# A change to a kernel

A Trainium2 kernel in raw Bass for eight cores. Each change is traced through the code before it is run; then its result is given, and at the end why.

## The inputs

From the reference program:

~~~python
kernel_name = 'mk_prb_d1_jaxref_r8_5e906a'
~~~

The reference program's inputs, by name, type and shape, before any split over the cores:

~~~text
L0_attn_x: float32 [2, 1024, 512]
L0_attn_Wq: float32 [512, 16, 32]
L0_attn_bq: float32 [16, 32]
L0_attn_Wk: float32 [512, 16, 8]
L0_attn_bk: float32 [16, 8]
L0_attn_Wv: float32 [512, 16, 8]
L0_attn_bv: float32 [16, 8]
L0_ffn_w1: float32 [1792, 512]
L0_ffn_w1_scale: float32 [14, 4]
L0_ffn_w3: float32 [1792, 512]
L0_ffn_w3_scale: float32 [14, 4]
L0_ffn_w2: float32 [512, 1792]
L0_ffn_w2_scale: float32 [4, 14]
~~~

## The kernel

This version passes the check below.

~~~python
from contextlib import ExitStack
import concourse.bass as bass
from concourse import mybir
F32 = mybir.dt.float32
BF16 = mybir.dt.bfloat16
F32R = mybir.dt.float32r
ALU = mybir.AluOpType
ACT = mybir.ActivationFunctionType
AX = mybir.AxisListType
CORES = 8
P = 128
EPS = 1e-5
WARM_UP, WARM_UP_MORE = 10, 4
GATE, UP, DOWN = 0, 1, 2
def fused_block(nc: bass.Bass, x, scales, biases, wq, wkv_all, first_gate, first_up, gu_all, dn_all, out):
    T, E = x.shape
    NBLK = dn_all.shape[0]
    MATS = 3
    KB = E // P
    TILES = T // P
    DH = wkv_all.shape[3]
    REP = wq.shape[2] // DH
    HKV = 8
    D = DH // HKV
    SCALES = MATS * KB
    BANK = 512
    QKV = 3 * DH
    GU_RING, DN_RING, H_RING = 4, 4, 4
    LAST = NBLK - 1
    BIAS_LO = 32
    BY_MATRIX = 4
    assert TILES == 2 and T <= BANK and DH == P and DH * REP == E == BANK and TILES * 2 * DH <= BANK
    assert NBLK * SCALES <= BANK and NBLK == 14 and biases.shape == (REP, QKV)
    EXP_STEP = 8
    STEADY = 4
    SCALE_AT = {n: [n + 3] for n in range(4, EXP_STEP)} | {n: [n + 2] for n in range(EXP_STEP + 1, NBLK - 2)}
    SPLIT_AT = {n: [n + 2] for n in range(4, NBLK - 2)}
    DN_AT = {n: [n - 1] for n in range(4, NBLK - 3)} | {NBLK - 3: [NBLK - 4, NBLK - 3], NBLK - 2: [NBLK - 2, LAST]}
    DN_SCALED_BY_DVE = [0, 1, EXP_STEP]
    DOWN_AT = {n: [n - 2] for n in range(2, NBLK)}
    LN_STEPS = ["stats0", "moments0", "less_mean0", "stats1", "moments1", "half", "guess", "square", "newton", "rstd"]
    VALUES_READ = 10
    x_tiles = x.rearrange("(t p) e -> t p e", p=P)
    out_tiles = out.rearrange("(t p) e -> t p e", p=P)
    def upto(blocks, n):
        return sum(b <= n for b in blocks)
    def gu_count(n, m):
        return 2 * n + m + 1 if n < BY_MATRIX else BY_MATRIX + n + 1
    def hi_count(n, m):
        return gu_count(n, m) - 1
    with ExitStack() as ctx:
        def sb(name, shape, dt=F32):
            return ctx.enter_context(nc.sbuf_tensor(name, shape, dt))
        def ps(name, shape):
            return ctx.enter_context(nc.psum_tensor(name, shape, F32))
        def sem(name):
            return ctx.enter_context(nc.semaphore(name))
        acc = sb("acc", [P, TILES, E])
        xn = sb("xn", [P, TILES, E])
        xT_hi = sb("xT_hi", [P, KB, T], F32R)
        xT_lo = sb("xT_lo", [P, KB, T], F32R)
        w_raw = sb("w_raw", [P, NBLK, MATS, E])
        gu_hi = sb("gu_hi", [P, GU_RING, 2, E], F32R)
        gu_lo = sb("gu_lo", [P, GU_RING, 2, E], F32R)
        dn_hi = sb("dn_hi", [P, DN_RING, E], F32R)
        dn_lo = sb("dn_lo", [P, DN_RING, E], F32R)
        gate = sb("gate", [P, H_RING, T])
        h_hi = sb("h_hi", [P, H_RING, T], F32R)
        h_lo = sb("h_lo", [P, H_RING, T], F32R)
        wq_raw = sb("wq_raw", [P, KB, DH * REP])
        wq_sum = sb("wq_sum", [P, KB, DH])
        wkv = sb("wkv", [P, KB, 2, DH])
        wqkv_hi = sb("wqkv_hi", [P, KB, 3, DH], F32R)
        wqkv_lo = sb("wqkv_lo", [P, KB, 3, DH], F32R)
        scale_row = sb("scale_row", [P, NBLK * SCALES])
        bias_raw = sb("bias_raw", [BIAS_LO + REP, QKV])
        bias_parts = sb("bias_parts", [BIAS_LO + REP, QKV], F32R)
        scale = sb("scale", [P, NBLK, SCALES])
        warm_up = sb("warm_up", [P, BANK], BF16)
        ident = sb("ident", [P, P])
        ones = sb("ones", [P, P])
        ones_r = sb("ones_r", [BIAS_LO + REP, P], F32R)
        query = sb("query", [P, TILES, DH])
        scores = sb("scores", [P, TILES, D, D])
        top = sb("top", [P, TILES, D])
        total = sb("total", [P, TILES, D])
        att_out = sb("att_out", [P, TILES, DH])
        stats = sb("stats", [P, TILES, 6])
        mean_var = sb("mean_var", [P, TILES, 2])
        less_mean = sb("less_mean", [P, 1])
        half, std, guess, square, newton, rstd = (
            sb(s, [P, TILES]) for s in ("half", "std", "guess", "square", "newton", "rstd"))
        eps = sb("eps", [P, 1])
        warm = sb("warm", [P, 2])
        products = wq_raw[:].rearrange("p kb n -> p (kb n)")
        ps_g = ps("ps_g", [P, 2, BANK])
        ps_u = ps("ps_u", [P, 2, BANK])
        ps_y = ps("ps_y", [P, TILES, BANK])
        ps_kv = ps("ps_kv", [P, TILES, 2 * DH])
        ps_scale = ps("ps_scale", [P, BANK])
        KB_HALVES = (slice(0, KB // 2), slice(KB // 2, KB))
        COL_HALVES = (slice(0, E // 2), slice(E // 2, E))
        x_turned = [b.rearrange("p (kb t) -> p kb t", t=T) for b in (ps_y[:, 0], ps_u[:, 1])]
        scale_ps = ps_scale[:, 0:NBLK * SCALES].rearrange("p (n s) -> p n s", n=NBLK)
        OUT_PIECES = [(0, slice(0, E), ps_y[:, 0]), (1, slice(0, E // 2), ps_kv[:, 0, 0:E // 2]),
                      (1, slice(E // 2, E), ps_scale[:, 0:E // 2])]
        x_in = [sem(f"x_in{t}") for t in range(TILES)]
        gu_in = [sem(f"gu_in{n}") for n in range(NBLK)]
        dn_in = [sem(f"dn_in{n}") for n in range(NBLK)]
        up0_in, scales_in, bias_in, wkv_in, wq_in, stored = (
            sem(s) for s in ("up0_in", "scales_in", "bias_in", "wkv_in", "wq_in", "stored"))
        bias_cleared, warm_up_set, eps_set, ones_set, row_cleared, ident_set, ln_ops, sqrt_done, centred, xn_act_done, xn_dve_done, t_done = (
            sem(s) for s in ("bias_cleared", "warm_up_set", "eps_set", "ones_set", "row_cleared", "ident_set", "ln_ops", "sqrt_done", "centred",
                             "xn_act_done", "xn_dve_done", "t_done"))
        xhi_done, xlo_done, ones_r_set, bias_hi_done, bias_lo_done = (
            sem(s) for s in ("xhi_done", "xlo_done", "ones_r_set", "bias_hi_done", "bias_lo_done"))
        scale_spread, scale_copied = (sem(s) for s in ("scale_spread", "scale_copied"))
        gu_scaled, gate0_hi_done, gu_hi_done, gu_lo_done = (
            sem(s) for s in ("gu_scaled", "gate0_hi_done", "gu_hi_done", "gu_lo_done"))
        dn_scaled_dve, dn_scaled_act, dn_hi_done, dn_lo_done = (
            sem(s) for s in ("dn_scaled_dve", "dn_scaled_act", "dn_hi_done", "dn_lo_done"))
        wkv_hi_done, wkv_lo_done, wq_summed, wq_hi_done, wq_lo_done = (
            sem(s) for s in ("wkv_hi_done", "wkv_lo_done", "wq_summed", "wq_hi_done", "wq_lo_done"))
        g_done, u_done, silu_done, prod_done, hhi_done, hlo_done, y_done, tile_done, most_added, acc_done = (
            sem(s) for s in ("g_done", "u_done", "silu_done", "prod_done", "hhi_done", "hlo_done", "y_done", "tile_done",
                             "most_added", "acc_done"))
        qkv_done, query_moved, kv_moved, att_ops, exp_ready, exp_done = (
            sem(s) for s in ("qkv_done", "query_moved", "kv_moved", "att_ops", "exp_ready", "exp_done"))
        block = ctx.enter_context(nc.Block())
        def by_kb(w):
            return w.rearrange("p (kb n) -> p kb n", kb=KB)
        def scale_operand(scales_of_block, first, count):
            return scales_of_block[:, first:first + count].unsqueeze(2).broadcast_to([P, count, P])
        @block.sync
        def _(sp):
            def load_gate_up(n):
                sp.dma_start(w_raw[:, n, GATE:UP + 1], gu_all[n - 1]).then_inc(gu_in[n], 16)
            def load_down(n):
                sp.dma_start(w_raw[:, n, DOWN], dn_all[n]).then_inc(dn_in[n], 16)
            for t in range(TILES):
                sp.dma_start(acc[:, t], x_tiles[t]).then_inc(x_in[t], 16)
            sp.dma_start(w_raw[:, 0, GATE], first_gate).then_inc(gu_in[0], 16)
            sp.dma_start(w_raw[:, 0, UP], first_up).then_inc(up0_in, 16)
            load_gate_up(1)
            load_gate_up(2)
            load_down(0)
            load_gate_up(3)
            load_down(1)
            sp.dma_start(wkv[:], wkv_all).then_inc(wkv_in, 16)
            sp.dma_start(wq_raw[:], wq).then_inc(wq_in, 16)
            for n in range(4, NBLK):
                load_gate_up(n)
                load_down(n - 2)
            load_down(LAST - 1)
            load_down(LAST)
            for i, (t, cols, _) in enumerate(OUT_PIECES):
                sp.wait_ge(acc_done, i + 1)
                sp.dma_start(out_tiles[t][:, cols], acc[:, t, cols]).then_inc(stored, 16)
            sp.wait_ge(stored, 16 * len(OUT_PIECES))
        @block.tensor
        def _(pe):
            def warm(count):
                for _i in range(count):
                    pe.matmul(ps_g[:, 0, :], warm_up[:, 0:P], warm_up[:], start=True, stop=True)
            def transpose_half(half):
                for t in (1, 0):
                    if t:
                        pe.wait_ge(xn_dve_done, half + 1)
                    else:
                        pe.wait_ge(xn_act_done, half + 1)
                    for i in range(KB // 2):
                        kb = KB_HALVES[half].start + i
                        last = pe.transpose(x_turned[half][:, i, t * P:(t + 1) * P], xn[:, t, kb * P:(kb + 1) * P], ident[:])
                last.then_inc(t_done, 1)
            def spread_scales():
                pe.wait_ge(scales_in, 16)
                pe.wait_ge(ones_set, 1)
                pe.matmul(ps_scale[:, 0:NBLK * SCALES], ones[:], scale_row[:], start=True, stop=True
                          ).then_inc(scale_spread, 1)
            def keys_values_queries_of(t):
                return ps_g[:, 1, 0:QKV] if t else ps_kv[:].rearrange("p t n -> p (t n)")[:, 0:QKV]
            def spread_biases(t):
                pe.matmul(keys_values_queries_of(t), ones_r[:], bias_parts[:], start=True, stop=False)
            def keys_values_queries(t):
                cols = slice(t * P, (t + 1) * P)
                to = keys_values_queries_of(t)
                parts = [(kb, a, w) for a, w in ((xT_hi, wqkv_hi), (xT_lo, wqkv_hi), (xT_hi, wqkv_lo)) for kb in range(KB)]
                for i, (kb, a, w) in enumerate(parts):
                    if i == 0:
                        pe.wait_ge(wkv_hi_done, 1)
                        pe.wait_ge(wq_hi_done, 1)
                    if i == 2 * KB:
                        pe.wait_ge(wkv_lo_done, 1)
                        pe.wait_ge(wq_lo_done, 1)
                    last = pe.matmul(to, a[:, kb, cols], w[:, kb].rearrange("p m n -> p (m n)"), start=False,
                                     stop=(i == len(parts) - 1))
                last.then_inc(qkv_done, 1)
            def first_gate_up():
                for w, xt, m, first, final in ((gu_hi, xT_hi, GATE, True, False), (gu_hi, xT_hi, UP, True, False),
                                               (gu_lo, xT_hi, GATE, False, False), (gu_hi, xT_lo, GATE, False, True),
                                               (gu_hi, xT_lo, UP, False, False), (gu_lo, xT_hi, UP, False, True)):
                    ps_m, done = (ps_g, g_done) if m == GATE else (ps_u, u_done)
                    if first and m == GATE:
                        pe.wait_ge(gate0_hi_done, 1)
                    elif first:
                        pe.wait_ge(bias_lo_done, 1)
                        spread_biases(0)
                        pe.wait_ge(gu_hi_done, hi_count(0, UP))
                    if w is gu_lo:
                        pe.wait_ge(gu_lo_done, gu_count(0, m))
                    if xt is xT_lo and m == GATE:
                        pe.wait_ge(xlo_done, 2)
                    for kb in range(KB):
                        if first and m == GATE:
                            pe.wait_ge(xhi_done, kb // (KB // 2) + 1)
                        last = pe.matmul(ps_m[:, 0, 0:T], w[:, 0, m, kb * P:(kb + 1) * P], xt[:, kb, :],
                                         start=first and kb == 0, stop=final and kb == KB - 1)
                    if final:
                        last.then_inc(done, 1)
            def gate_up(n):
                for m, ps_m, done, freed in ((GATE, ps_g, g_done, silu_done), (UP, ps_u, u_done, hlo_done)):
                    if n >= 2:
                        pe.wait_ge(freed, n - 1)
                    pe.wait_ge(gu_hi_done, hi_count(n, m))
                    parts = [(kb, w, xt) for w, xt in ((gu_hi, xT_hi), (gu_hi, xT_lo), (gu_lo, xT_hi))
                             for kb in range(KB)]
                    for i, (kb, w, xt) in enumerate(parts):
                        if i == 2 * KB:
                            pe.wait_ge(gu_lo_done, gu_count(n, m))
                        last = pe.matmul(ps_m[:, n % 2, 0:T], w[:, n % GU_RING, m, kb * P:(kb + 1) * P], xt[:, kb, :],
                                         start=(i == 0), stop=(i == len(parts) - 1))
                    last.then_inc(done, 1)
            def down_parts(n):
                hi, lo = h_hi[:, n % H_RING], h_lo[:, n % H_RING]
                w_hi, w_lo = dn_hi[:, n % DN_RING], dn_lo[:, n % DN_RING]
                return [(hi, w_hi), (lo, w_hi), (hi, w_lo)]
            def down_tile(n, t, to, cols=slice(0, E), first=False, final=False):
                for i, (h, w) in enumerate(down_parts(n)):
                    if i == 1:
                        pe.wait_ge(hlo_done, n + 1)
                    if i == 2:
                        pe.wait_ge(dn_lo_done, n + 1)
                    last = pe.matmul(to, h[:, t * P:(t + 1) * P], w[:, cols], start=first and i == 0,
                                     stop=final and i == 2)
                return last
            def wait_down(n):
                pe.wait_ge(dn_hi_done, n + 1)
                pe.wait_ge(hhi_done, n + 1)
            def down(n):
                wait_down(n)
                for t in range(TILES):
                    last = down_tile(n, t, ps_y[:, t], first=n == 0, final=n == LAST - 2 and t == 1)
                last.then_inc(y_done, 1)
            def last_downs():
                wait_down(LAST - 1)
                pe.wait_ge(att_ops, VALUES_READ)
                pe.wait_ge(gu_scaled, gu_count(LAST, UP))
                for t, cols, to in OUT_PIECES:
                    down_tile(LAST - 1, t, to, cols, first=t == 1)
                    if t == 0:
                        wait_down(LAST)
                    down_tile(LAST, t, to, cols, final=True).then_inc(tile_done, 1)
            pe.wait_ge(warm_up_set, 1)
            warm(WARM_UP)
            spread_scales()
            warm(WARM_UP_MORE)
            pe.wait_ge(ident_set, 1)
            for half in range(2):
                transpose_half(half)
            first_gate_up()
            for n in range(1, NBLK):
                gate_up(n)
                for earlier in DOWN_AT.get(n, []):
                    down(earlier)
                if n == 3:
                    keys_values_queries(0)
                    pe.wait_ge(silu_done, n + 1)
                    spread_biases(1)
                    keys_values_queries(1)
                if n == 4:
                    pe.wait_ge(kv_moved, 1)
            last_downs()
        @block.scalar
        def _(act):
            def square_roots():
                act.wait_ge(ln_ops, LN_STEPS.index("moments1") + 1)
                nc.scalar.activation(std[:], mean_var[:, :, 1], ACT.Sqrt, bias=eps[:]).then_inc(sqrt_done, 1)
            def centre():
                act.wait_ge(ln_ops, LN_STEPS.index("less_mean0") + 1)
                nc.scalar.activation(xn[:, 0], acc[:, 0], ACT.Identity, bias=less_mean[:]).then_inc(centred, 1)
            def normalize():
                act.wait_ge(centred, 1)
                act.wait_ge(ln_ops, LN_STEPS.index("rstd") + 1)
                for cols in COL_HALVES:
                    nc.scalar.mul(xn[:, 0, cols], xn[:, 0, cols], rstd[:, 0:1]).then_inc(xn_act_done, 1)
            def key_value_weights_hi():
                act.wait_ge(wkv_in, 16)
                nc.scalar.copy(wqkv_hi[:, :, 0:2], wkv[:]).then_inc(wkv_hi_done, 1)
            def query_weights_hi():
                act.wait_ge(wq_summed, 1)
                nc.scalar.copy(wqkv_hi[:, :, 2], wq_sum[:]).then_inc(wq_hi_done, 1)
            def x_hi(half):
                act.wait_ge(t_done, half + 1)
                nc.scalar.copy(xT_hi[:, KB_HALVES[half]], x_turned[half]).then_inc(xhi_done, 1)
            def copy_scales():
                act.wait_ge(scale_spread, 1)
                nc.scalar.copy(scale[:], scale_ps).then_inc(scale_copied, 1)
            def matrix_hi(n, m):
                act.wait_ge(gu_scaled, gu_count(n, m))
                nc.scalar.copy(gu_hi[:, n, m], w_raw[:, n, m]).then_inc(gu_hi_done, 1)
            def gate_up_hi(n):
                act.wait_ge(gu_scaled, gu_count(n, UP))
                if n >= GU_RING:
                    act.wait_ge(u_done, n - GU_RING + 1)
                nc.scalar.copy(gu_hi[:, n % GU_RING], w_raw[:, n, GATE:UP + 1]).then_inc(gu_hi_done, 1)
            def down_scale(n):
                act.wait_ge(dn_in[n], 16)
                for j in range(KB):
                    w = w_raw[:, n, DOWN, j * P:(j + 1) * P]
                    s = DOWN * KB + j
                    last = nc.scalar.mul(w, w, scale[:, n, s:s + 1])
                last.then_inc(dn_scaled_act, 1)
            def down_hi(n):
                if n not in DN_SCALED_BY_DVE:
                    act.wait_ge(dn_scaled_act, n + 1 - upto(DN_SCALED_BY_DVE, n))
                else:
                    act.wait_ge(dn_scaled_dve, upto(DN_SCALED_BY_DVE, n))
                if n >= DN_RING:
                    act.wait_ge(y_done, n - DN_RING + 1)
                nc.scalar.copy(dn_hi[:, n % DN_RING], w_raw[:, n, DOWN]).then_inc(dn_hi_done, 1)
            def move_queries_keys_values():
                act.wait_ge(qkv_done, TILES)
                both = ps_kv[:].rearrange("p t n -> p (t n)")
                nc.scalar.copy(query[:, 0], both[:, 2 * DH:QKV]).then_inc(query_moved, 1)
                nc.scalar.copy(query[:, 1], ps_g[:, 1, 2 * DH:QKV]).then_inc(query_moved, 1)
                act.wait_ge(query_moved, TILES)
                nc.scalar.copy(ps_kv[:, 1], ps_g[:, 1, 0:2 * DH]).then_inc(kv_moved, 1)
            def silu(n):
                act.wait_ge(g_done, n + 1)
                if n >= H_RING:
                    act.wait_ge(prod_done, n - H_RING + 1)
                nc.scalar.activation(gate[:, n % H_RING], ps_g[:, n % 2, 0:T], ACT.Silu).then_inc(silu_done, 1)
            def hidden_hi(n):
                act.wait_ge(prod_done, n + 1)
                if n >= H_RING:
                    act.wait_ge(y_done, n - H_RING + 1)
                nc.scalar.copy(h_hi[:, n % H_RING], ps_u[:, n % 2, 0:T]).then_inc(hhi_done, 1)
            act.wait_ge(row_cleared, 1)
            act.dma_start(scale_row[0:1, :], scales).then_inc(scales_in, 16)
            act.wait_ge(bias_cleared, 1)
            for row in (0, BIAS_LO):
                act.dma_start(bias_raw[row:row + REP], biases).then_inc(bias_in, 16)
            act.wait_ge(eps_set, 1)
            nc.scalar.activation(warm[:, 0:1], eps[:], ACT.Sqrt, bias=eps[:])
            centre()
            square_roots()
            copy_scales()
            normalize()
            x_hi(0)
            x_hi(1)
            matrix_hi(0, UP)
            nc.scalar.activation(warm[:, 1:2], eps[:], ACT.Silu)
            matrix_hi(1, GATE)
            matrix_hi(1, UP)
            silu(0)
            matrix_hi(2, GATE)
            matrix_hi(2, UP)
            hidden_hi(0)
            down_hi(0)
            silu(1)
            matrix_hi(3, GATE)
            matrix_hi(3, UP)
            hidden_hi(1)
            down_hi(1)
            silu(2)
            key_value_weights_hi()
            hidden_hi(2)
            query_weights_hi()
            silu(3)
            gate_up_hi(4)
            down_scale(2)
            down_hi(2)
            gate_up_hi(5)
            move_queries_keys_values()
            for n in range(STEADY, NBLK):
                silu(n)
                hidden_hi(n - 1)
                if n == EXP_STEP:
                    act.wait_ge(exp_ready, 1)
                    nc.scalar.activation(scores[:], scores[:], ACT.Exp, scale=float(D) ** -0.5).then_inc(exp_done, 1)
                for b in DN_AT.get(n, []):
                    if b not in DN_SCALED_BY_DVE:
                        down_scale(b)
                    down_hi(b)
                for later in SPLIT_AT.get(n, []):
                    gate_up_hi(later)
            hidden_hi(LAST)
        @block.gpsimd
        def _(pool):
            def gate_up_lo(n):
                pool.wait_ge(gu_hi_done, hi_count(n, UP))
                nc.gpsimd.tensor_tensor(gu_lo[:, n % GU_RING], w_raw[:, n, GATE:UP + 1],
                                        gu_hi[:, n % GU_RING].bitcast(F32), ALU.subtract).then_inc(gu_lo_done, 1)
            def down_lo(n):
                pool.wait_ge(dn_hi_done, n + 1)
                nc.gpsimd.tensor_tensor(dn_lo[:, n % DN_RING], w_raw[:, n, DOWN], dn_hi[:, n % DN_RING].bitcast(F32),
                                        ALU.subtract).then_inc(dn_lo_done, 1)
            nc.gpsimd.memset(scale_row[:], 0.0).then_inc(row_cleared, 1)
            nc.gpsimd.memset(bias_raw[:], 0.0).then_inc(bias_cleared, 1)
            nc.gpsimd.memset(eps[:], EPS).then_inc(eps_set, 1)
            nc.gpsimd.memset(ones[:], 1.0).then_inc(ones_set, 1)
            pool.wait_ge(ones_set, 1)
            nc.gpsimd.affine_select(ident[:], ones[:], pattern=[[-1, P]], base=0, channel_multiplier=1,
                                    compare_op=ALU.is_equal, fill=0.0).then_inc(ident_set, 1)
            nc.gpsimd.tensor_copy(ones_r[:], ones[0:BIAS_LO + REP, :]).then_inc(ones_r_set, 1)
            pool.wait_ge(ones_r_set, 1)
            pool.wait_ge(bias_in, 2 * 16)
            nc.gpsimd.tensor_copy(bias_parts[:], bias_raw[:]).then_inc(bias_hi_done, 1)
            pool.wait_ge(bias_hi_done, 1)
            low = bias_parts[BIAS_LO:BIAS_LO + REP]
            nc.gpsimd.tensor_tensor(low, bias_raw[BIAS_LO:BIAS_LO + REP], low.bitcast(F32), ALU.subtract
                                    ).then_inc(bias_lo_done, 1)
            pool.wait_ge(bias_lo_done, 1)
            pool.wait_ge(xn_dve_done, 2)
            pool.wait_ge(gate0_hi_done, 1)
            nc.gpsimd.tensor_tensor(gu_lo[:, 0, GATE], w_raw[:, 0, GATE], gu_hi[:, 0, GATE].bitcast(F32), ALU.subtract
                                    ).then_inc(gu_lo_done, 1)
            for n in range(BY_MATRIX):
                for m in (GATE, UP)[n == 0:]:
                    pool.wait_ge(gu_hi_done, hi_count(n, m))
                    nc.gpsimd.tensor_tensor(gu_lo[:, n, m], w_raw[:, n, m], gu_hi[:, n, m].bitcast(F32), ALU.subtract
                                            ).then_inc(gu_lo_done, 1)
                if n >= 2:
                    down_lo(n - 2)
            pool.wait_ge(wkv_hi_done, 1)
            nc.gpsimd.tensor_tensor(wqkv_lo[:, :, 0:2], wkv[:], wqkv_hi[:, :, 0:2].bitcast(F32), ALU.subtract
                                    ).then_inc(wkv_lo_done, 1)
            gate_up_lo(4)
            down_lo(2)
            gate_up_lo(5)
            for n in range(STEADY, NBLK):
                for b in DN_AT.get(n, []):
                    down_lo(b)
                for later in SPLIT_AT.get(n, []):
                    gate_up_lo(later)
        @block.vector
        def _(dve):
            def layernorm():
                def behind(*steps):
                    dve.wait_ge(ln_ops, max(LN_STEPS.index(step) + 1 for step in steps))
                dve.wait_ge(x_in[0], 16)
                nc.vector.bn_stats(stats[:, 0], acc[:, 0]).then_inc(ln_ops, 1)
                behind("stats0")
                nc.vector.bn_aggr(mean_var[:, 0], stats[:, 0]).then_inc(ln_ops, 1)
                behind("moments0")
                nc.vector.tensor_scalar(less_mean[:], mean_var[:, 0, 0:1], -1.0, None, ALU.mult).then_inc(ln_ops, 1)
                dve.wait_ge(x_in[1], 16)
                nc.vector.bn_stats(stats[:, 1], acc[:, 1]).then_inc(ln_ops, 1)
                behind("stats1")
                nc.vector.bn_aggr(mean_var[:, 1], stats[:, 1]).then_inc(ln_ops, 1)
                behind("moments1")
                nc.vector.tensor_scalar(half[:], mean_var[:, :, 1], EPS, -0.5, ALU.add, ALU.mult).then_inc(ln_ops, 1)
                dve.wait_ge(sqrt_done, 1)
                nc.vector.reciprocal(guess[:], std[:]).then_inc(ln_ops, 1)
                behind("guess")
                nc.vector.tensor_tensor(square[:], guess[:], guess[:], ALU.mult).then_inc(ln_ops, 1)
                behind("half", "square")
                nc.vector.tensor_tensor(newton[:], square[:], half[:], ALU.mult).then_inc(ln_ops, 1)
                behind("newton")
                nc.vector.scalar_tensor_tensor(rstd[:], newton[:], 1.5, guess[:], ALU.add, ALU.mult).then_inc(ln_ops, 1)
            def normalize():
                dve.wait_ge(ln_ops, LN_STEPS.index("rstd") + 1)
                for cols in COL_HALVES:
                    nc.vector.tensor_scalar(xn[:, 1, cols], acc[:, 1, cols], mean_var[:, 1, 0:1], rstd[:, 1:2],
                                            ALU.subtract, ALU.mult).then_inc(xn_dve_done, 1)
            def first_gate_hi():
                dve.wait_ge(gu_scaled, 1)
                nc.vector.tensor_copy(gu_hi[:, 0, GATE], w_raw[:, 0, GATE]).then_inc(gate0_hi_done, 1)
            def x_lo(half):
                dve.wait_ge(xhi_done, half + 1)
                kbs = KB_HALVES[half]
                nc.vector.tensor_tensor(xT_lo[:, kbs], x_turned[half], xT_hi[:, kbs].bitcast(F32), ALU.subtract
                                        ).then_inc(xlo_done, 1)
            def scale_matrix(n, m):
                if m == GATE:
                    dve.wait_ge(gu_in[n], 16)
                elif n == 0:
                    dve.wait_ge(up0_in, 16)
                if n == 0 and m == GATE:
                    dve.wait_ge(scale_copied, 1)
                w = by_kb(w_raw[:, n, m])
                nc.vector.tensor_tensor(w, w, scale_operand(scale_ps[:, n], m * KB, KB), ALU.mult
                                        ).then_inc(gu_scaled, 1)
            def scale_gate_up(n):
                dve.wait_ge(gu_in[n], 16)
                w = w_raw[:, n, GATE:UP + 1].rearrange("p m (kb n) -> p (m kb) n", kb=KB)
                nc.vector.tensor_tensor(w, w, scale_operand(scale_ps[:, n], 0, 2 * KB), ALU.mult).then_inc(gu_scaled, 1)
            def scale_down(n):
                dve.wait_ge(dn_in[n], 16)
                w = by_kb(w_raw[:, n, DOWN])
                nc.vector.tensor_tensor(w, w, scale_operand(scale_ps[:, n], DOWN * KB, KB), ALU.mult
                                        ).then_inc(dn_scaled_dve, 1)
            def hidden_product(n):
                dve.wait_ge(silu_done, n + 1)
                dve.wait_ge(u_done, n + 1)
                up = ps_u[:, n % 2, 0:T]
                nc.vector.tensor_tensor(up, gate[:, n % H_RING], up, ALU.mult).then_inc(prod_done, 1)
            def hidden_lo(n):
                dve.wait_ge(hhi_done, n + 1)
                if n >= H_RING:
                    dve.wait_ge(y_done, n - H_RING + 1)
                nc.vector.tensor_tensor(h_lo[:, n % H_RING], ps_u[:, n % 2, 0:T], h_hi[:, n % H_RING].bitcast(F32),
                                        ALU.subtract).then_inc(hlo_done, 1)
            def sum_query_weights():
                dve.wait_ge(wq_in, 16)
                nc.vector.tensor_reduce(wq_sum[:], wq_raw[:].rearrange("p kb (n r) -> p kb n r", r=REP), AX.X,
                                        ALU.add).then_inc(wq_summed, 1)
            def query_weights_lo():
                dve.wait_ge(wq_hi_done, 1)
                nc.vector.tensor_tensor(wqkv_lo[:, :, 2], wq_sum[:], wqkv_hi[:, :, 2].bitcast(F32), ALU.subtract
                                        ).then_inc(wq_lo_done, 1)
            att = [0]
            def att_op(ins):
                att[0] += 1
                ins.then_inc(att_ops, 1)
            def att_wait():
                dve.wait_ge(att_ops, att[0])
            deh = products.rearrange("p (d e h) -> p d e h", d=D, e=D)
            dhe = products.rearrange("p (d h e) -> p d h e", d=D, h=HKV)
            def key_products(t):
                if t == 0:
                    dve.wait_ge(kv_moved, 1)
                else:
                    att_wait()
                q = query[:, t].rearrange("p (d h) -> p d h", d=D)
                k = ps_kv[:, t, 0:DH].rearrange("p (e h) -> p e h", e=D)
                att_op(nc.vector.tensor_tensor(deh, q.unsqueeze(2).broadcast_to([P, D, D, HKV]),
                                               k.unsqueeze(1).broadcast_to([P, D, D, HKV]), ALU.mult))
            def score_sums(t):
                att_wait()
                att_op(nc.vector.tensor_reduce(scores[:, t], deh, AX.X, ALU.add))
            def subtract_top():
                att_wait()
                att_op(nc.vector.tensor_reduce(top[:], scores[:], AX.X, ALU.max))
                att_wait()
                nc.vector.tensor_tensor(scores[:], scores[:], top[:].unsqueeze(3).broadcast_to([P, TILES, D, D]),
                                        ALU.subtract).then_inc(exp_ready, 1)
            def softmax_total():
                dve.wait_ge(exp_done, 1)
                att_op(nc.vector.tensor_reduce(total[:], scores[:], AX.X, ALU.add))
                att_wait()
                att_op(nc.vector.reciprocal(total[:], total[:]))
            def value_products(t):
                att_wait()
                v = ps_kv[:, t, DH:2 * DH].rearrange("p (e h) -> p h e", e=D)
                att_op(nc.vector.tensor_tensor(dhe, scores[:, t].unsqueeze(2).broadcast_to([P, D, HKV, D]),
                                               v.unsqueeze(1).broadcast_to([P, D, HKV, D]), ALU.mult))
            def value_sums(t):
                att_wait()
                att_op(nc.vector.tensor_reduce(att_out[:, t].rearrange("p (d h) -> p d h", d=D), dhe, AX.X, ALU.add))
            def add_attention():
                att_wait()
                o = att_out[:].rearrange("p t (d h) -> p t d h", d=D)
                att_op(nc.vector.tensor_tensor(o, o, total[:].unsqueeze(3).broadcast_to([P, TILES, D, HKV]), ALU.mult))
                att_wait()
                a = acc[:].rearrange("p t (n r) -> p t n r", r=REP)
                att_op(nc.vector.tensor_tensor(a, a, att_out[:].unsqueeze(3).broadcast_to([P, TILES, DH, REP]),
                                               ALU.add))
            after_step = {
                4: [lambda: score_sums(0)],
                5: [lambda: key_products(1)],
                6: [lambda: score_sums(1)],
                7: [subtract_top],
                8: [softmax_total, lambda: value_products(0)],
                9: [lambda: value_sums(0)],
                10: [lambda: value_products(1)],
                11: [lambda: value_sums(1)],
                12: [add_attention],
            }
            nc.vector.memset(warm_up[:], 0.0).then_inc(warm_up_set, 1)
            layernorm()
            normalize()
            scale_matrix(0, GATE)
            first_gate_hi()
            scale_matrix(0, UP)
            x_lo(0)
            x_lo(1)
            for n, m in ((1, GATE), (1, UP), (2, GATE), (2, UP)):
                scale_matrix(n, m)
            hidden_product(0)
            scale_down(0)
            scale_matrix(3, GATE)
            hidden_lo(0)
            scale_matrix(3, UP)
            scale_down(1)
            hidden_product(1)
            hidden_lo(1)
            hidden_product(2)
            hidden_lo(2)
            sum_query_weights()
            query_weights_lo()
            scale_gate_up(4)
            hidden_product(3)
            scale_gate_up(5)
            scale_gate_up(6)
            key_products(0)
            for n in range(STEADY, NBLK):
                hidden_lo(n - 1)
                hidden_product(n)
                for later in SCALE_AT.get(n, []):
                    scale_gate_up(later)
                for piece in after_step.get(n, []):
                    piece()
                if n == EXP_STEP:
                    scale_down(n)
            hidden_lo(LAST)
            att_wait()
            dve.wait_ge(y_done, LAST - 1)
            nc.vector.tensor_tensor(acc[:, 1], acc[:, 1], ps_y[:, 1], ALU.add).then_inc(most_added, 1)
            for i, (t, cols, summed) in enumerate(OUT_PIECES):
                dve.wait_ge(tile_done, i + 1)
                if i == 1:
                    dve.wait_ge(most_added, 1)
                nc.vector.tensor_tensor(acc[:, t, cols], acc[:, t, cols], summed, ALU.add).then_inc(acc_done, 1)
def kernel(L0_attn_x, L0_attn_Wq, L0_attn_bq, L0_attn_Wk, L0_attn_bk, L0_attn_Wv, L0_attn_bv,
           L0_ffn_w1, L0_ffn_w1_scale, L0_ffn_w3, L0_ffn_w3_scale, L0_ffn_w2, L0_ffn_w2_scale):
    import numpy as np
    import concourse.bacc as bacc
    from concourse.bass_utils import run_bass_kernel_spmd
    def rows_first(w):
        n, k = w.shape
        return w.reshape(n // P, P, k // P, P).transpose(0, 3, 2, 1).reshape(n // P, P, k)
    def k_blocks(w):
        w = np.asarray(w)
        return w.reshape(w.shape[0] // P, P, -1).transpose(1, 0, 2)
    x = np.asarray(L0_attn_x)
    x_parts = x.reshape(CORES, -1, x.shape[-1])
    w1, w3, w2 = (np.asarray(w) for w in (L0_ffn_w1, L0_ffn_w3, L0_ffn_w2))
    inter, dim = w1.shape
    gate_rows, up_rows = rows_first(w1), rows_first(w3)
    scales = np.concatenate([np.asarray(L0_ffn_w1_scale), np.asarray(L0_ffn_w3_scale),
                             np.asarray(L0_ffn_w2_scale).T], axis=1)
    bq, bk, bv = (np.asarray(b).reshape(-1) for b in (L0_attn_bq, L0_attn_bk, L0_attn_bv))
    kv = bk.size
    biases = np.zeros((bq.size // kv, 3 * kv), np.float32)
    biases[0, :2 * kv] = np.concatenate([bk, bv])
    biases[:, 2 * kv:] = bq.reshape(kv, -1).T
    shared = {
        "scales": scales.reshape(1, -1), "biases": biases, "wq": k_blocks(L0_attn_Wq), "wkv_all": np.stack([k_blocks(L0_attn_Wk), k_blocks(L0_attn_Wv)], axis=2),
        "first_gate": gate_rows[0], "first_up": up_rows[0], "gu_all": np.stack([gate_rows[1:], up_rows[1:]], axis=2),
        "dn_all": w2.T.reshape(inter // P, P, dim),
    }
    shared = {name: np.ascontiguousarray(a) for name, a in shared.items()}
    in_maps = [{"x": np.ascontiguousarray(part), **shared} for part in x_parts]
    nc = bacc.Bacc("TRN2", target_bir_lowering=False, num_devices=1)
    args = [nc.dram_tensor(name, a.shape, mybir.dt.from_np(a.dtype), kind="ExternalInput").ap()
            for name, a in in_maps[0].items()]
    out = nc.dram_tensor("out", x_parts[0].shape, F32, kind="ExternalOutput").ap()
    fused_block(nc, *args, out)
    result = run_bass_kernel_spmd(nc, in_maps, core_ids=list(range(CORES)))
    return np.stack([r["out"] for r in result.results]).reshape(x.shape)
~~~

## The check

Each version is built for the chip and then run in the instruction-level simulator with its race detector on. The run must end, and the outputs must be finite and agree with the reference within bounds. A version can fail by a data race, a semaphore race, a deadlock, NaN or inf, wrong values, a read of memory that it has not written, or a refusal by the build. The simulator fills memory that was never written with NaN and refuses most reads of bytes that still belong to an earlier tile.

## Change 1, to the kernel above

~~~diff
--- before.py
+++ after.py
@@ -35,10 +35,10 @@
     STEADY = 4
     SCALE_AT = {n: [n + 3] for n in range(4, EXP_STEP)} | {n: [n + 2] for n in range(EXP_STEP + 1, NBLK - 2)}
     SPLIT_AT = {n: [n + 2] for n in range(4, NBLK - 2)}
-    DN_AT = {n: [n - 1] for n in range(4, NBLK - 3)} | {NBLK - 3: [NBLK - 4, NBLK - 3], NBLK - 2: [NBLK - 2, LAST]}
+    DN_AT = {n: [n - 1] for n in range(4, NBLK - 2)} | {NBLK - 2: [NBLK - 3, NBLK - 2], LAST: [LAST]}
     DN_SCALED_BY_DVE = [0, 1, EXP_STEP]
     DOWN_AT = {n: [n - 2] for n in range(2, NBLK)}
-    LN_STEPS = ["stats0", "moments0", "less_mean0", "stats1", "moments1", "half", "guess", "square", "newton", "rstd"]
+    LN_STEPS = ["stats0", "moments0", "less_mean0", "stats1", "moments1", "variance", "inverse", "guess", "newton", "rstd"]
     VALUES_READ = 10
     x_tiles = x.rearrange("(t p) e -> t p e", p=P)
     out_tiles = out.rearrange("(t p) e -> t p e", p=P)
@@ -46,8 +46,11 @@
         return sum(b <= n for b in blocks)
     def gu_count(n, m):
         return 2 * n + m + 1 if n < BY_MATRIX else BY_MATRIX + n + 1
+    FIRST = [(0, GATE), (0, UP), (1, GATE)]
+    def scaled_count(n, m):
+        return gu_count(n, m) - 1 if (n, m) > (1, GATE) else n * 2 + m + 1
     def hi_count(n, m):
-        return gu_count(n, m) - 1
+        return gu_count(n, m) - len(FIRST)
     with ExitStack() as ctx:
         def sb(name, shape, dt=F32):
             return ctx.enter_context(nc.sbuf_tensor(name, shape, dt))
@@ -62,6 +65,7 @@
         w_raw = sb("w_raw", [P, NBLK, MATS, E])
         gu_hi = sb("gu_hi", [P, GU_RING, 2, E], F32R)
         gu_lo = sb("gu_lo", [P, GU_RING, 2, E], F32R)
+        gate1 = sb("gate1", [P, E])
         dn_hi = sb("dn_hi", [P, DN_RING, E], F32R)
         dn_lo = sb("dn_lo", [P, DN_RING, E], F32R)
         gate = sb("gate", [P, H_RING, T])
@@ -73,13 +77,13 @@
         wqkv_hi = sb("wqkv_hi", [P, KB, 3, DH], F32R)
         wqkv_lo = sb("wqkv_lo", [P, KB, 3, DH], F32R)
         scale_row = sb("scale_row", [P, NBLK * SCALES])
-        bias_raw = sb("bias_raw", [BIAS_LO + REP, QKV])
-        bias_parts = sb("bias_parts", [BIAS_LO + REP, QKV], F32R)
+        bias_raw = sb("bias_raw", [P, QKV])
+        bias_parts = sb("bias_parts", [P, QKV], F32R)
         scale = sb("scale", [P, NBLK, SCALES])
         warm_up = sb("warm_up", [P, BANK], BF16)
         ident = sb("ident", [P, P])
         ones = sb("ones", [P, P])
-        ones_r = sb("ones_r", [BIAS_LO + REP, P], F32R)
+        ones_r = sb("ones_r", [P, P], F32R)
         query = sb("query", [P, TILES, DH])
         scores = sb("scores", [P, TILES, D, D])
         top = sb("top", [P, TILES, D])
@@ -88,8 +92,8 @@
         stats = sb("stats", [P, TILES, 6])
         mean_var = sb("mean_var", [P, TILES, 2])
         less_mean = sb("less_mean", [P, 1])
-        half, std, guess, square, newton, rstd = (
-            sb(s, [P, TILES]) for s in ("half", "std", "guess", "square", "newton", "rstd"))
+        variance, inverse, std, guess, newton, rstd = (
+            sb(s, [P, TILES]) for s in ("variance", "inverse", "std", "guess", "newton", "rstd"))
         eps = sb("eps", [P, 1])
         warm = sb("warm", [P, 2])
         products = wq_raw[:].rearrange("p kb n -> p (kb n)")
@@ -115,8 +119,8 @@
         xhi_done, xlo_done, ones_r_set, bias_hi_done, bias_lo_done = (
             sem(s) for s in ("xhi_done", "xlo_done", "ones_r_set", "bias_hi_done", "bias_lo_done"))
         scale_spread, scale_copied = (sem(s) for s in ("scale_spread", "scale_copied"))
-        gu_scaled, gate0_hi_done, gu_hi_done, gu_lo_done = (
-            sem(s) for s in ("gu_scaled", "gate0_hi_done", "gu_hi_done", "gu_lo_done"))
+        gu_scaled, gate1_scaled, first_hi_done, gu_hi_done, gu_lo_done = (
+            sem(s) for s in ("gu_scaled", "gate1_scaled", "first_hi_done", "gu_hi_done", "gu_lo_done"))
         dn_scaled_dve, dn_scaled_act, dn_hi_done, dn_lo_done = (
             sem(s) for s in ("dn_scaled_dve", "dn_scaled_act", "dn_hi_done", "dn_lo_done"))
         wkv_hi_done, wkv_lo_done, wq_summed, wq_hi_done, wq_lo_done = (
@@ -196,32 +200,40 @@
                                      stop=(i == len(parts) - 1))
                 last.then_inc(qkv_done, 1)
             def first_gate_up():
-                for w, xt, m, first, final in ((gu_hi, xT_hi, GATE, True, False), (gu_hi, xT_hi, UP, True, False),
-                                               (gu_lo, xT_hi, GATE, False, False), (gu_hi, xT_lo, GATE, False, True),
-                                               (gu_hi, xT_lo, UP, False, False), (gu_lo, xT_hi, UP, False, True)):
-                    ps_m, done = (ps_g, g_done) if m == GATE else (ps_u, u_done)
-                    if first and m == GATE:
-                        pe.wait_ge(gate0_hi_done, 1)
-                    elif first:
-                        pe.wait_ge(bias_lo_done, 1)
-                        spread_biases(0)
-                        pe.wait_ge(gu_hi_done, hi_count(0, UP))
-                    if w is gu_lo:
-                        pe.wait_ge(gu_lo_done, gu_count(0, m))
-                    if xt is xT_lo and m == GATE:
-                        pe.wait_ge(xlo_done, 2)
+                matrices = ((GATE, ps_g, g_done), (UP, ps_u, u_done))
+                halves = [range(half * KB // 2, (half + 1) * KB // 2) for half in range(2)]
+                for m, ps_m, _done in matrices:
+                    pe.wait_ge(first_hi_done, FIRST.index((0, m)) + 1)
+                    for half in range(2):
+                        if m == GATE:
+                            pe.wait_ge(xhi_done, half + 1)
+                        for kb in halves[half]:
+                            pe.matmul(ps_m[:, 0, 0:T], gu_hi[:, 0, m, kb * P:(kb + 1) * P], xT_hi[:, kb, :],
+                                      start=kb == 0, stop=False)
+                def low_weights(m, ps_m, final):
+                    pe.wait_ge(gu_lo_done, gu_count(0, m))
                     for kb in range(KB):
-                        if first and m == GATE:
-                            pe.wait_ge(xhi_done, kb // (KB // 2) + 1)
-                        last = pe.matmul(ps_m[:, 0, 0:T], w[:, 0, m, kb * P:(kb + 1) * P], xt[:, kb, :],
-                                         start=first and kb == 0, stop=final and kb == KB - 1)
-                    if final:
-                        last.then_inc(done, 1)
+                        last = pe.matmul(ps_m[:, 0, 0:T], gu_lo[:, 0, m, kb * P:(kb + 1) * P], xT_hi[:, kb, :],
+                                         start=False, stop=final and kb == KB - 1)
+                    return last
+                low_weights(GATE, ps_g, False)
+                for half in range(2):
+                    pe.wait_ge(xlo_done, half + 1)
+                    for m, ps_m, done in matrices:
+                        for kb in halves[half]:
+                            last = pe.matmul(ps_m[:, 0, 0:T], gu_hi[:, 0, m, kb * P:(kb + 1) * P], xT_lo[:, kb, :],
+                                             start=False, stop=m == GATE and kb == KB - 1)
+                        if m == GATE and half:
+                            last.then_inc(done, 1)
+                low_weights(UP, ps_u, True).then_inc(u_done, 1)
             def gate_up(n):
                 for m, ps_m, done, freed in ((GATE, ps_g, g_done, silu_done), (UP, ps_u, u_done, hlo_done)):
                     if n >= 2:
                         pe.wait_ge(freed, n - 1)
-                    pe.wait_ge(gu_hi_done, hi_count(n, m))
+                    if (n, m) in FIRST:
+                        pe.wait_ge(first_hi_done, FIRST.index((n, m)) + 1)
+                    else:
+                        pe.wait_ge(gu_hi_done, hi_count(n, m))
                     parts = [(kb, w, xt) for w, xt in ((gu_hi, xT_hi), (gu_hi, xT_lo), (gu_lo, xT_hi))
                              for kb in range(KB)]
                     for i, (kb, w, xt) in enumerate(parts):
@@ -267,6 +279,8 @@
             pe.wait_ge(ident_set, 1)
             for half in range(2):
                 transpose_half(half)
+            pe.wait_ge(bias_lo_done, 1)
+            spread_biases(0)
             first_gate_up()
             for n in range(1, NBLK):
                 gate_up(n)
@@ -306,13 +320,20 @@
                 act.wait_ge(scale_spread, 1)
                 nc.scalar.copy(scale[:], scale_ps).then_inc(scale_copied, 1)
             def matrix_hi(n, m):
-                act.wait_ge(gu_scaled, gu_count(n, m))
+                act.wait_ge(gu_scaled, scaled_count(n, m))
                 nc.scalar.copy(gu_hi[:, n, m], w_raw[:, n, m]).then_inc(gu_hi_done, 1)
             def gate_up_hi(n):
-                act.wait_ge(gu_scaled, gu_count(n, UP))
+                act.wait_ge(gu_scaled, scaled_count(n, UP))
                 if n >= GU_RING:
                     act.wait_ge(u_done, n - GU_RING + 1)
                 nc.scalar.copy(gu_hi[:, n % GU_RING], w_raw[:, n, GATE:UP + 1]).then_inc(gu_hi_done, 1)
+            def scale_second_gate():
+                act.wait_ge(gu_in[1], 16)
+                for kb in range(KB):
+                    cols = slice(kb * P, (kb + 1) * P)
+                    s = GATE * KB + kb
+                    last = nc.scalar.mul(gate1[:, cols], w_raw[:, 1, GATE, cols], scale[:, 1, s:s + 1])
+                last.then_inc(gate1_scaled, 1)
             def down_scale(n):
                 act.wait_ge(dn_in[n], 16)
                 for j in range(KB):
@@ -358,9 +379,8 @@
             normalize()
             x_hi(0)
             x_hi(1)
-            matrix_hi(0, UP)
             nc.scalar.activation(warm[:, 1:2], eps[:], ACT.Silu)
-            matrix_hi(1, GATE)
+            scale_second_gate()
             matrix_hi(1, UP)
             silu(0)
             matrix_hi(2, GATE)
@@ -412,7 +432,7 @@
             pool.wait_ge(ones_set, 1)
             nc.gpsimd.affine_select(ident[:], ones[:], pattern=[[-1, P]], base=0, channel_multiplier=1,
                                     compare_op=ALU.is_equal, fill=0.0).then_inc(ident_set, 1)
-            nc.gpsimd.tensor_copy(ones_r[:], ones[0:BIAS_LO + REP, :]).then_inc(ones_r_set, 1)
+            nc.gpsimd.tensor_copy(ones_r[:], ones[:]).then_inc(ones_r_set, 1)
             pool.wait_ge(ones_r_set, 1)
             pool.wait_ge(bias_in, 2 * 16)
             nc.gpsimd.tensor_copy(bias_parts[:], bias_raw[:]).then_inc(bias_hi_done, 1)
@@ -421,12 +441,16 @@
             nc.gpsimd.tensor_tensor(low, bias_raw[BIAS_LO:BIAS_LO + REP], low.bitcast(F32), ALU.subtract
                                     ).then_inc(bias_lo_done, 1)
             pool.wait_ge(bias_lo_done, 1)
-            pool.wait_ge(xn_dve_done, 2)
-            pool.wait_ge(gate0_hi_done, 1)
-            nc.gpsimd.tensor_tensor(gu_lo[:, 0, GATE], w_raw[:, 0, GATE], gu_hi[:, 0, GATE].bitcast(F32), ALU.subtract
-                                    ).then_inc(gu_lo_done, 1)
-            for n in range(BY_MATRIX):
-                for m in (GATE, UP)[n == 0:]:
+            for n, m, scaled in ((0, GATE, w_raw[:, 0, GATE]), (0, UP, w_raw[:, 0, UP]), (1, GATE, gate1[:])):
+                if n:
+                    pool.wait_ge(gate1_scaled, 1)
+                else:
+                    pool.wait_ge(gu_scaled, scaled_count(n, m))
+                pool.wait_ge(first_hi_done, FIRST.index((n, m)) + 1)
+                nc.gpsimd.tensor_tensor(gu_lo[:, n, m], scaled, gu_hi[:, n, m].bitcast(F32), ALU.subtract
+                                        ).then_inc(gu_lo_done, 1)
+            for n in range(1, BY_MATRIX):
+                for m in (GATE, UP)[n == 1:]:
                     pool.wait_ge(gu_hi_done, hi_count(n, m))
                     nc.gpsimd.tensor_tensor(gu_lo[:, n, m], w_raw[:, n, m], gu_hi[:, n, m].bitcast(F32), ALU.subtract
                                             ).then_inc(gu_lo_done, 1)
@@ -459,13 +483,14 @@
                 behind("stats1")
                 nc.vector.bn_aggr(mean_var[:, 1], stats[:, 1]).then_inc(ln_ops, 1)
                 behind("moments1")
-                nc.vector.tensor_scalar(half[:], mean_var[:, :, 1], EPS, -0.5, ALU.add, ALU.mult).then_inc(ln_ops, 1)
+                nc.vector.tensor_scalar(variance[:], mean_var[:, :, 1], EPS, None, ALU.add).then_inc(ln_ops, 1)
+                behind("variance")
+                nc.vector.reciprocal(inverse[:], variance[:]).then_inc(ln_ops, 1)
                 dve.wait_ge(sqrt_done, 1)
-                nc.vector.reciprocal(guess[:], std[:]).then_inc(ln_ops, 1)
+                behind("inverse")
+                nc.vector.tensor_tensor(guess[:], std[:], inverse[:], ALU.mult).then_inc(ln_ops, 1)
                 behind("guess")
-                nc.vector.tensor_tensor(square[:], guess[:], guess[:], ALU.mult).then_inc(ln_ops, 1)
-                behind("half", "square")
-                nc.vector.tensor_tensor(newton[:], square[:], half[:], ALU.mult).then_inc(ln_ops, 1)
+                nc.vector.scalar_tensor_tensor(newton[:], guess[:], -0.5, std[:], ALU.mult, ALU.mult).then_inc(ln_ops, 1)
                 behind("newton")
                 nc.vector.scalar_tensor_tensor(rstd[:], newton[:], 1.5, guess[:], ALU.add, ALU.mult).then_inc(ln_ops, 1)
             def normalize():
@@ -475,7 +500,14 @@
                                             ALU.subtract, ALU.mult).then_inc(xn_dve_done, 1)
             def first_gate_hi():
                 dve.wait_ge(gu_scaled, 1)
-                nc.vector.tensor_copy(gu_hi[:, 0, GATE], w_raw[:, 0, GATE]).then_inc(gate0_hi_done, 1)
+                nc.vector.tensor_copy(gu_hi[:, 0, GATE], w_raw[:, 0, GATE]).then_inc(first_hi_done, 1)
+            def scaled_hi(n, m):
+                if n == 0:
+                    dve.wait_ge(up0_in, 16)
+                else:
+                    dve.wait_ge(gu_in[n], 16)
+                nc.vector.tensor_tensor(by_kb(gu_hi[:, n, m]), by_kb(w_raw[:, n, m]), scale_operand(scale_ps[:, n], m * KB, KB),
+                                        ALU.mult).then_inc(first_hi_done, 1)
             def x_lo(half):
                 dve.wait_ge(xhi_done, half + 1)
                 kbs = KB_HALVES[half]
@@ -484,8 +516,6 @@
             def scale_matrix(n, m):
                 if m == GATE:
                     dve.wait_ge(gu_in[n], 16)
-                elif n == 0:
-                    dve.wait_ge(up0_in, 16)
                 if n == 0 and m == GATE:
                     dve.wait_ge(scale_copied, 1)
                 w = by_kb(w_raw[:, n, m])
@@ -582,10 +612,12 @@
             normalize()
             scale_matrix(0, GATE)
             first_gate_hi()
+            scaled_hi(0, UP)
             scale_matrix(0, UP)
             x_lo(0)
             x_lo(1)
-            for n, m in ((1, GATE), (1, UP), (2, GATE), (2, UP)):
+            scaled_hi(1, GATE)
+            for n, m in ((1, UP), (2, GATE), (2, UP)):
                 scale_matrix(n, m)
             hidden_product(0)
             scale_down(0)
@@ -598,8 +630,8 @@
             hidden_product(2)
             hidden_lo(2)
             sum_query_weights()
+            scale_gate_up(4)
             query_weights_lo()
-            scale_gate_up(4)
             hidden_product(3)
             scale_gate_up(5)
             scale_gate_up(6)
~~~

### Trace

1. Hunks in order.
 - `DN_AT`: b = 3..10 at n = 4..11, [11, 12] at 12, [13] at 13.
 - `LN_STEPS`: new names, still ten.
 - `scaled_count` and `FIRST` are new; `hi_count` becomes `gu_count - 3`.
 - SBUF: `gate1` [P, 512] is new; `bias_raw`, `bias_parts`, `ones_r` grow to 128 partitions; `half`/`square` become `variance`/`inverse`.
 - Semaphores: `gate1_scaled` is new, and `first_hi_done` replaces `gate0_hi_done`.
 - PE: `first_gate_up` is reordered; `gate_up` waits on `first_hi_done` for (1, GATE); `spread_biases(0)` moves ahead of `first_gate_up`.
 - ACT: `matrix_hi` and `gate_up_hi` wait on `scaled_count`; `scale_second_gate` replaces `matrix_hi(0, UP)` and `matrix_hi(1, GATE)`.
 - Pool: `ones_r` is copied in full, three first residuals come from a new loop, and the `xn_dve_done` wait goes.
 - DVE: new Newton arithmetic, `scaled_hi`, scale (1, GATE) dropped from the `scale_matrix` list, and `scale_gate_up(4)` moved before `query_weights_lo()`.

2. `DN_AT` first trip, n = 4, b = 3: ACT `down_hi(3)` waits for `dn_scaled_act` >= 4 - 2 = 2, met by blocks 2 and 3. Middle, n = 9, b = 8: it waits for `dn_scaled_dve` >= 3, and DVE runs `scale_down(8)` in its step 8. Last, n = 13, b = 13: `y_done` >= 10, i.e. `down(9)`, which PE issues after `gate_up(11)`. PE's `down(n-2)` needs `down_hi(n-2)`, done in ACT step n-1, or for block 11 step 12, ahead of PE's `down(11)` after `gate_up(13)`. Pool follows the same list. No cycle here.

3. Does Pool still read a `dn_hi` slot as it is overwritten? `down_hi(b)` waits for `y_done >= b - 3`, and `down(b-4)` itself waited for `dn_lo_done >= b - 3`. That line orders the reuse.

4. Newton: `variance` = v+eps, `inverse` = 1/variance, `guess` = std*inverse, `newton` = -0.5*guess*std, `rstd` = (newton+1.5)*guess. This is one Newton step about 1/std. `std` is covered by `sqrt_done`, `inverse` by `behind("inverse")` = 7, `guess` by 8, `newton` by 9. ACT's waits use "moments1" = 5, "less_mean0" = 3 and "rstd" = 10. These hold.

5. Biases: `memset(bias_raw[:], 0.0)` covers all 128 partitions before the two DMAs, and `bias_parts` and `ones_r` are copied whole. Extra rows add 1*0. The early `spread_biases(0)` starts the `ps_kv` bank, which nobody else touches before the block 3 accumulation. It waits for `bias_lo_done`, and Pool reaches that without needing PE.

6. Growth: 2048 bytes per partition for `gate1`. Main tensors: `w_raw` 86016, `gu_*` 32768, `dn_*` 16384, `acc`+`xn`+`xT_*` 16384, `gate`+`h_*` 12288, `wq_raw` 8192, `wkv` 4096, `wqkv_*` 12288, and about 13600 in the rest. The total is near 204000 of about 212992 usable, so there is space.

7. `first_hi_done`: `first_gate_hi` 1, `scaled_hi(0, UP)` 2, `scaled_hi(1, GATE)` 3. PE waits for 1, 2, 3 and Pool for the same. `gu_hi_done`: `matrix_hi(1, UP)` gives 1, and `hi_count(1, UP)` = 4 - 3 = 1. (2, GATE): 5 - 3 = 2. (3, UP): 8 - 3 = 5. Block 4: 9 - 3 = 6, the sixth increment. Block 13: 18 - 3 = 15, the fifteenth. `gu_lo_done` gets 1, 2, 3 from the new loop, then (1, UP) gives 4 = `gu_count(1, UP)`. All match.

8. Does `scaled_hi(0, UP)` read unscaled data once and no more? It reads raw `w_raw`, and `scale_matrix(0, UP)` follows it in DVE's FIFO and writes in place. Pool's residual waits for `gu_scaled` >= 2 and `first_hi_done` >= 2. `scale_matrix(1, UP)` has no DMA wait of its own, but `scaled_hi(1, GATE)` has just waited for `gu_in[1]`.

9. `scale_second_gate` reads `scale`, written by ACT's own `copy_scales()`, and the removed `matrix_hi(0, UP)` used to carry a wait through DVE. Is the read ordered? After the copy, ACT's `normalize` increments `xn_act_done`, PE's transposes wait on it, and `x_hi` waits for `t_done`. The Trainium skill's ScalarE queue is strict FIFO, so this increment follows the copy. Both engines only read `w_raw[:, 1, GATE]`; nobody scales it in place now.

10. `first_gate_up`: `ps_g` bank 0 and `ps_u` bank 0 each start at kb = 0 once. The interleaved groups are in different banks, so neither `start` clears the other. GATE stops at kb = 3 of the low x pass, UP in `low_weights(UP, ps_u, True)`. `gate_up(1)` writes `ps_u` bank 1 after `xlo_done` >= 2, so DVE's read of `x_turned[1]` is finished.

11. `gu_scaled` increments: `scale_matrix(0, GATE)` 1, (0, UP) 2, (1, UP) 3, (2, GATE) 4, (2, UP) 5, (3, GATE) 6, (3, UP) 7. Then `scale_gate_up`: 4, 5, 6 directly, 7..10 from n = 4..7, 11..13 from n = 9..11, ten calls. Final value: 17. ACT's `scaled_count`: (1, UP) = 3, (2, GATE) = 4, block 4 = 8, block 13 = 17, all reachable.

12. Are there other waits on `gu_scaled`? DVE's `first_gate_hi` wants 1 and Pool wants 1 and 2. In `last_downs` stands the untouched line `pe.wait_ge(gu_scaled, gu_count(LAST, UP))`. `gu_count(13, UP)` = 4 + 13 + 1 = 18. `scaled_hi(1, GATE)` increments `first_hi_done`, and `scale_second_gate` increments `gate1_scaled`; neither increments `gu_scaled`. The wait asks for 18 while the last value is 17.

13. Follow it: PE stops there after `gate_up(13)` and `down(11)`, so `tile_done` stays 0. DVE adds `ps_y[:, 1]` once `y_done` >= 12, then waits for `tile_done` >= 1. SP waits for `acc_done` >= 1. Nothing remaining raises `gu_scaled`.

14. Moved `scale_gate_up(4)`: it waits only for `gu_in[4]`, a load queued without condition. ACT's `query_weights_hi` needs `wq_summed`, which is issued earlier. No cycle arises.

15. Weighing: layernorm, bias, ring and `DN_AT` changes close, and no unordered access was found before the tail. The certain fault, on every schedule, is PE waiting for 18 on a semaphore that ends at 17. The run is expected to hang in `last_downs` with no output stored.

Verdict before the run: it deadlocks (chance of passing: 2 in 100).

### Result

The version deadlocked.

~~~text
DeadlockException: Deadlock detected!
simulate(): machine quiescent with 12 timeline(s) still parked — deadlock:
  Core 0: PE is stuck at I-730 (Matmult, kernel.py:255): gu_scaled (Sem155) is 17 and must be >= 18. Everything found on this core that adds to it has run; DVE I-1259 (TensorTensor, kernel.py:527) is the last in program order.
  Core 0: PL is stuck at I-1305 (EventSemaphore, just after kernel.py:426): barrier_Pool_Activation_PE_DVE_SP_gather (Sem96) is 1 and must be >= 4. PE I-1298 (Drain, just after kernel.py:255) would add 1, but comes 20 instructions after I-730, where PE is stuck; 2 more instructions would add to it.
  Core 0: SP is stuck at I-86 (DMACopy, kernel.py:162): acc_done (Sem178) is 0 and must be >= 1. DVE I-1285 (TensorTensor, kernel.py:656) would add 1, but DVE is stuck at it; 2 more instructions would add to it.
  Core 0: ACT is stuck at I-1297 (EventSemaphore, just after kernel.py:368): barrier_Pool_Activation_PE_DVE_SP_release (Sem97) is 0 and must be >= 1. PL I-1306 (EventSemaphore) would add 4, but comes 1 instruction after I-1305, where PL is stuck.
  Core 0: DVE is stuck at I-1285 (TensorTensor, kernel.py:65
~~~

## Trying a fix

Step 12 found this fault. The message's stuck PE Matmult is held by the wait in `last_downs`: `gu_count(LAST, UP)` is 18, `gu_scaled` ends at 17. The wait needs `scaled_count(LAST, UP)`. The SP and DVE waits on `acc_done` and beyond follow from it; the DVE line is cut.

~~~diff
--- before.py
+++ after.py
@@ -267,5 +267,5 @@
                 wait_down(LAST - 1)
                 pe.wait_ge(att_ops, VALUES_READ)
-                pe.wait_ge(gu_scaled, gu_count(LAST, UP))
+                pe.wait_ge(gu_scaled, scaled_count(LAST, UP))
                 for t, cols, to in OUT_PIECES:
                     down_tile(LAST - 1, t, to, cols, first=t == 1)
~~~

`scaled_count(13, UP)` is 18 - 1 = 17, the count of DVE's last `scale_gate_up(13)`, so PE still enters the `ps_scale` bank only after the last DVE read of it. No space or semaphore is added. The risk is a fault hidden behind the hang: the output tail has not run. It looks sound, so a pass is likely. Chance of passing: 92 in 100.

The patched version passed the check.

The pass confirms that 17 is a count PE can wait for and that the tail runs clean; the patched version was not run on a chip. The patch cures the fault, adds no order and gives up nothing. The try says "The SP and DVE waits on `acc_done` and beyond"; only SP waits for `acc_done`, and DVE waits for `tile_done`. By the code, removing the line would also do, though that was not run: `gate_up(13)` waits for `gate_up_hi(13)`, which itself waits for `gu_scaled` 17.

## Why change 1 failed

A wait above the final count of a semaphore that only rises never ends; the code and the message give this rule. Before the change, gate 1 went through `scale_matrix`, whose eight calls and the ten of `scale_gate_up` raised `gu_scaled` to 18, so the same wait was met. A chip would hang too, since the Trainium skill, under Debugging Trainium Hangs, lists unsatisfiable semaphore waits as a cause; not run.

The trace in hindsight. The forecast before the run was right, and steps 11 and 12 decided it. Step 13 traced the parked DVE and SP correctly. Step 2 says `down_hi(n-2)` is "done in ACT step n-1", but for n = 2, 3 and 4 the calls `down_hi(0)`, `down_hi(1)` and `down_hi(2)` stand before ACT's loop, which starts at 4; the conclusion there holds. The pass of the patched version settles the doubts on space, the `DN_AT` order, the early bias spread and the moved `scale_gate_up(4)` for this check. For a chip, step 9's reliance on ACT queue order stays not run.

To carry over. When a change moves one producer off a counting semaphore, recount its final value and test every remaining wait on it, including waits in unchanged lines that still use the old count function.
